# A change to a kernel

A Trainium2 kernel in raw Bass. Each change is traced through the code before it is run; then its result is given, and at the end why.

## The inputs

From the reference program:

~~~python
kernel_name = 'mk_decoder_postln_d1_seqx_r4_e0d5b6'
~~~

The reference program's inputs, by name, type and shape:

~~~text
x: float32 [2, 1024, 256]
ctx_1024: float32 [2, 77, 256]
mask_BxSxS2_ik1: int32 [2, 1024, 77]
L0_attn_Wq: float32 [256, 256]
L0_attn_Wk: float32 [256, 256]
L0_attn_Wv: float32 [256, 256]
L0_xattn_Wq: float32 [256, 256]
L0_xattn_bq: float32 [256]
L0_xattn_Wk: float32 [256, 256]
L0_xattn_bk: float32 [256]
L0_xattn_Wv: float32 [256, 256]
L0_xattn_bv: float32 [256]
L0_xattn_Wo: float32 [256, 256]
L0_xattn_bo: float32 [256]
L0_ffn_Wg: float32 [256, 8]
L0_ffn_bg: float32 [8]
L0_ffn_W1: float32 [8, 256, 512]
L0_ffn_b1: float32 [8, 512]
L0_ffn_W2: float32 [8, 512, 256]
L0_ffn_b2: float32 [8, 256]
L0_ffn_gamma: float32 [256]
L0_ffn_beta: float32 [256]
~~~

## The kernel

This version passes the check below. Parts that the changes do not touch are left out, as marked.

~~~python
from contextlib import ExitStack
import concourse.bass as bass
from concourse import mybir
ALU = mybir.AluOpType
ACT = mybir.ActivationFunctionType
AX_X = mybir.AxisListType.X
F32 = mybir.dt.float32
BF16 = mybir.dt.bfloat16
I32 = mybir.dt.int32
U32 = mybir.dt.uint32
P = 128
B, S, D = 2, 1024, 256
H, HD = 16, 16
SC = 77
NE, F = 8, 512
NT = B * S // P
C2 = D // P
TG = B * S // 512
GH = 4
NG = H // GH
NGRP = B * NG
KT = S // P
UNITS = 2 * NGRP
STEPS = KT * GH
VW = 32
PR = 8
EPS = 1e-5
INV4 = 0.25
MASKED = -4.0e9
NO_CAP = 3.0e38
SR = 4
FAR = 3
HALF = H // 2
VC = -(-HALF * SC // P)
VROWS = [min(P, HALF * SC - c * P) for c in range(VC)]
TURNS = [[(h, c) for c in range(VC - 1)] for h in range(2)] + [[(h, VC - 1) for h in range(2)]]
V_RUNS = []
for _h in range(HALF):
    _s = 0
    while _s < SC:
        _r = _h * SC + _s
        _n = min(SC - _s, P - _r % P)
        V_RUNS.append((_h, _s, _n, _r // P, _r % P))
        _s += _n
MAXROW = 96
KROWS = 98
AHEAD = 6
Q_BLOCKS = ((0, 0, 3), (48, 0, 2), (80, 0, 1))
# ... lines 49 to 55 stand in the diff
    with ExitStack() as ctx:
        def sb(name, shape, dt=F32):
            return ctx.enter_context(nc.sbuf_tensor(name, shape, dt))
        def sem(name):
            return ctx.enter_context(nc.semaphore(name))
        bank = [ctx.enter_context(nc.psum_tensor(f"bank{i}", [P, 512], F32)) for i in range(4, 8)]
        quad = ctx.enter_context(nc.psum_tensor("quad", [P, 4, 512], F32))
        bank = [quad[:, i, :] for i in range(4)] + [b[:, :] for b in bank]
        scratch = {w: nc.dram_tensor(f"{w}_parts", (2 * B, 3, HD, 2 * GH * S), BF16, kind="Internal").ap()
                   for w in "qk"}
        ident = sb("ident", [P, P])
        ident16 = sb("ident16", [P, P], BF16)
        block8 = sb("block8", [P, 8])
        iota8 = sb("iota8", [P, NE])
        w_in = {n: sb(n, [P, C2, D]) for n in ("wq", "wk", "wv", "cwq", "cwk", "cwv", "cwo")}
        xres = sb("xres", [P, NT, D])
        attn = sb("attn", [P, 4, 4, 4, GH * HD])
        acc = attn[:, :, :, :, :].rearrange("p a k q c -> p (a k q c)").rearrange("p (n d) -> p n d", d=D)
        stats = sb("stats", [P, NT, 6])
        lnv = sb("lnv", [P, 8, NT])
        ctxT = sb("ctxT", [P, C2, B * SC])
        k2T = sb("k2T", [P, 2, B * SC])
        kbd = sb("kbd", [P, B, 2, 8, SC])
        v2 = sb("v2", [SC, B, D])
        vbd = sb("vbd", [P, B, 2, VC, P])
        cap = sb("cap", [P, NT, SC])
        maski = cap[:, :, :].bitcast(I32)
        power = sb("power", [P, NT])
        rows = {n: sb(f"{n}_row", [P, D]) for n in ("cbv", "cbo", "gamma", "beta")}
        cbq, cbk = sb("cbq", [P, 2]), sb("cbk", [P, 2])
        wg = sb("wg", [P, C2, NE])
        bg = sb("bg", [P, NE])
        b1 = sb("b1", [P, NE, FC])
        one = sb("one", [P, 1])
        b1e = sb("b1e", [P, 2, FC])
        b2d = sb("b2d", [P, 4, D])
# ... lines 92 to 102 left out
        probs = sb1("probs", [P, PR, 512])
        rowmax = sb1("rowmax", [P, 2, 16])
        negparts = sb1("negparts", [P, 2, 32], BF16)
        negrows = sb1("negrows", [32, 2, P], BF16)
        outT = sb1("outT", [P, 512])
        rden = sb1("rden", [P, 16])
        first.close()
        w1raw = sb("w1raw", [P, C2, F])
        w2raw = sb("w2raw", [P, FC, D])
        w1 = [[sb(f"w1_{i}{j}", [P, C2, F], BF16) for j in "hl"] for i in range(2)]
        w2 = [[sb(f"w2_{i}{j}", [P, FC, D], BF16) for j in "hl"] for i in range(2)]
        x1 = sb("x1", [P, 4, D])
        x2T = sb("x2T", [P, C2, B * S])
        x2h = sb("x2h", [P, C2, B * S], BF16)
        x2l = sb("x2l", [P, C2, B * S], BF16)
        second = ctx.enter_context(ExitStack())
        def sb2(name, shape, dt=F32):
            return second.enter_context(nc.sbuf_tensor(name, shape, dt))
        x1T = sb2("x1T", [P, C2, 512])
        q2T = sb2("q2T", [P, 2, 512])
        sc2 = sb2("sc2", [P, SR, H, SC])
        max2 = sb2("max2", [P, SR, H])
        sum2 = sb2("sum2", [P, SR, H])
        inv2 = sb2("inv2", [P, SR, H])
        pT = sb2("pT", [P, 2, VC, 512])
        o2T = sb2("o2T", [P, 2, 512])
        second.close()
        logits = sb("logits", [P, NT, NE])
        top = sb("top", [P, NT, 8])
        topi = sb("topi", [P, NT, 8], U32)
        topf = sb("topf", [P, NT, 8])
        gw = sb("gw", [P, NT, 4])
        pick = sb("pick", [P, 2, NT, NE])
        gates = sb("gates", [P, NT, NE])
        gT = sb("gT", [P, P])
# ... lines 138 to 144 stand in the diff
        v_ready, v_done, v_zeroed = sem("v_ready"), sem("v_done"), sem("v_zeroed")
        ones_set = sem("ones_set")
        stack_loaded = [sem(f"stack_loaded{i}") for i in range(2)]
        vslot_loaded = [sem(f"vslot_loaded{i}") for i in range(2)]
        max_ready, max_taken = sem("max_ready"), sem("max_taken")
        neg_hi, neg_parts, neg_turned, neg_rows = map(sem, ("neg_hi", "neg_parts", "neg_turned", "neg_rows"))
        neg_loaded = sem("neg_loaded")
# ... lines 152 to 158 stand in the diff
        v2_placed, v2_zeroed = sem("v2_placed"), sem("v2_zeroed")
        q2_ready, q2_done = sem("q2_ready"), sem("q2_done")
        s2_ready, s2_taken, s2_max, s2_shifted, p2_exp = map(sem, ("s2_ready", "s2_taken", "s2_max", "s2_shifted", "p2_exp"))
        s2_summed, s2_recip, p2_done, p2_turned, pT_done = map(sem, ("s2_summed", "s2_recip", "p2_done", "p2_turned", "pT_done"))
        o2_ready, o2T_done = sem("o2_ready"), sem("o2T_done")
        y2_ready, y2_done = sem("y2_ready"), sem("y2_done")
        x2_done, x2_turned, x2T_done, x2h_done, x2l_done = map(sem, ("x2_done", "x2_turned", "x2T_done", "x2h_done", "x2l_done"))
        logits_ready, gap_done, gap_exp, stat_done, mom_done = map(sem, ("logits_ready", "gap_done", "gap_exp", "stat_done", "mom_done"))
        pool_chain, xb_done = sem("pool_chain"), sem("xb_done")
        gates_done, gates_turned, gT_done, bias_ready, acc_set = map(sem, ("gates_done", "gates_turned", "gT_done", "bias_ready", "acc_set"))
        w_fetched = [sem("w1_fetched"), sem("w2_fetched")]
        out_done = sem("out_done")
        w_split = sem("w_split")
        h_ready, hid_done, hh_done, hl_done = map(sem, ("h_ready", "hid_done", "hh_done", "hl_done"))
        e_ready, e_added = sem("e_ready"), sem("e_added")
        block = ctx.enter_context(nc.Block())
        ORDER = [(0, 0), (0, 1), (1, 0), (0, 2), (1, 1), (0, 3), (1, 2), (1, 3)]
        MOMENTS = [o for o in ORDER if o[1] < TG - 1]
        X1_BANK, Q2_BANK = [0, 6, 6, 6], [2, 6, 6, 6]
        DIVIDED = ((1,), (1, 2), (), (1,))
        START2 = (2, 3, 5)
        NORM2 = (5, 8, 12)
        QK_JOBS, V_JOBS = 4 * TG, 2 * TG
        QK_BANK = [4 + n % 2 for n in range(QK_JOBS)]
        V_BANK = [6 + m % 2 for m in range(V_JOBS)]
        def unit_slot(k):
            return (k // 2) % 2
        @block.sync
        def _(sp):
            sp.dma_start(w_in["wq"][:, :, :], t["wqT"].rearrange("(c p) n -> p c n", p=P)).then_inc(loaded["w_loaded"], 16)
            for g in range(TG):
                sp.dma_start(xT[:, :, g * 512:(g + 1) * 512],
                             t["xT"].rearrange("(c p) n -> p c n", p=P)[:, :, g * 512:(g + 1) * 512]).then_inc(xT_loaded[g], 16)
                if g == 0:
# ... lines 193 to 212 stand in the diff
                sp.wait_ge(parts_done, n + 1)
                for part in range(3):
                    layout = {"q": "d (h j s) -> h j d s", "k": "d (j h s) -> h j d s"}[w]
                    dst = scratch[w][b * 2 + half, part, :, :].rearrange(layout, h=2, s=512)[g % 2]
                    sp.dma_start(dst, parts[:, n % 3, part, :]).then_inc(parts_stored[n % 3], 16)
            def load_group(pair, slot):
                for row, part, n in Q_BLOCKS:
                    src = scratch["q"][bass.ds(pair, 1), part:part + n, :, :].rearrange("o r d (h g s) -> g (o r d) h s", h=2, g=2)[slot]
                    sp.dma_start(qstack[slot][row:row + n * HD, :, :, :].rearrange("p h j s -> p h (j s)"), src).then_inc(stack_loaded[slot], 16)
                for row, part, n in K_BLOCKS:
                    src = scratch["k"][bass.ds(pair, 1), part:part + n, :, :].rearrange("o r d (g s) -> g (o r d) s", g=2)[slot]
                    sp.dma_start(kstack[slot][row:row + n * HD, :, :].rearrange("p j s -> p (j s)"), src).then_inc(stack_loaded[slot], 16)
                sp.dma_start(vslot[slot][:, :, :, :].rearrange("p k j c -> p (k j c)"),
                             v_all[:, bass.ds(pair * 2 + slot, 1), :, :, :].rearrange("p o k j c -> p (o k j c)")).then_inc(vslot_loaded[slot], 16)
            def load_negmax(rows_done, k1):
                slot, half = unit_slot(k1), k1 % 2
                sp.wait_ge(neg_rows, rows_done)
                for part in range(2):
                    sp.dma_start(qstack[slot][MAXROW + part:MAXROW + part + 1, half, :, :],
                                 negrows[part * 16:part * 16 + 16, k1 % 2, :]).then_inc(neg_loaded, 16)
            for n in range(8):
                store_parts(n)
            for i in range(3):
# ... lines 236 to 243 stand in the diff
                sp.wait_ge(parts_stored[i], 48 * len(range(i, QK_JOBS, 3)))
            sp.wait_ge(v_done, V_JOBS)
            sp.wait_ge(v2_done, 1)
            sp.wait_ge(v2_zeroed, 1)
            for h, s0, n, c, row in V_RUNS:
                sp.dma_start(vbd[row:row + n, :, :, c, h * HD:(h + 1) * HD].rearrange("p b h d -> p (b h) d"),
                             v2[s0:s0 + n, :, :].rearrange("p b (h d) -> p (b h) d", h=2)[:, :, h * HD:(h + 1) * HD]).then_inc(v2_placed, 16)
            def sp_unit(it, k, last):
                u = it * 4 + k
                if not (last and k == 3):
                    load_negmax(u + 2, k + 1)
                if k % 2 == 1 and not last:
                    sp.wait_ge(probs_used, u * STEPS + (STEPS + PR))
                    load_group(it + 1, unit_slot(k))
# ... lines 258 to 263 stand in the diff
                    sp_unit(it, k, False)
            for k in range(4):
                sp_unit(3, k, True)
            for e in range(1, 3):
                sp.wait_ge(w_split, e * 5)
                fetch_expert(e)
            with sp.Fori(3, NE) as e:
                sp.wait_ge(w_split, e * 5)
                fetch_expert(e)
            out_v = t["out"].rearrange("(n p) d -> p n d", p=P)
            for n in range(NT):
                sp.wait_ge(out_done, n + 1)
                sp.dma_start(out_v[:, n, :], acc[:, n, :]).then_inc(out_stored, 16)
            sp.wait_ge(out_stored, 16 * NT)
        @block.tensor
        def _(pe):
            def project(g, between=lambda: None):
                pe.wait_ge(xT_loaded[g], 16)
                for job in range(4):
                    between()
                    n = 4 * g + job
                    if n == 0:
                        pe.wait_ge(loaded["w_loaded"], 48)
                    if n >= 2:
                        pe.wait_ge(rest_done, n - 1)
                    w = w_in[("wq", "wk")[job // 2]]
                    half = job % 2
                    for c in range(C2):
                        mm = pe.matmul(bank[QK_BANK[n]], w[:, c, half * P:half * P + P], xT[:, c, g * 512:g * 512 + 512],
                                       start=(c == 0), stop=(c == C2 - 1))
                    mm.then_inc(qk_ready, 1)
                for pair in range(2):
                    between()
                    m = 2 * g + pair
                    if m >= 2:
                        pe.wait_ge(v_done, m - 1)
# ... lines 300 to 304 left out
                    for i in range(2):
                        tok = g * 512 + (2 * pair + i) * P
                        for c in range(C2):
                            mm = pe.matmul(bank[V_BANK[m]][:, i * D:(i + 1) * D], xT[:, c, tok:tok + P], w_in["wv"][:, c, :],
                                           start=(c == 0), stop=(c == C2 - 1))
                    mm.then_inc(v_ready, 1)
            def max_pair(u, k, p, halves=(0, 1)):
                slot, half, j, qt = unit_slot(k), k % 2, p // 4, p % 4
                if 0 in halves:
                    pe.wait_ge(max_taken, u * 16 + p + 1)
                q = qstack[slot][0:MAXROW, half, j, qt * P:qt * P + P]
                for e in halves:
                    mm = pe.matmul(bank[2 * (p % 2) + e], q, kstack[slot][0:MAXROW, j, e * 512:e * 512 + 512],
                                   start=True, stop=True)
                if e == 1:
                    mm.then_inc(max_ready, 1)
            def turn_negmax(u, k, first=False):
                if first:
                    pe.wait_ge(v_done, V_JOBS - 2)
                else:
                    pe.wait_ge(o_normed, u)
                pe.wait_ge(neg_parts, u + 1)
                pe.transpose(bank[7].bitcast(BF16)[0:32, 0:P], negparts[:, k % 2, :], ident16[:, :]).then_inc(neg_turned, 1)
            def scores(u, k, i):
                slot, half, kt, j = unit_slot(k), k % 2, i // 4, i % 4
                pe.wait_ge(probs_ready, u * STEPS + i + 1)
                mm = pe.matmul(bank[4 + i % 2], kstack[slot][0:KROWS, j, kt * P:kt * P + P],
                               qstack[slot][0:KROWS, half, j, :], start=True, stop=True)
                mm.then_inc(scores_ready, 1)
                return mm
            def values(u, k, i):
                slot, kt, j = unit_slot(k), i // 4, i % 4
                pe.wait_ge(probs_ready, u * STEPS + i + 3)
                pe.matmul(bank[6][32 * j:32 * j + VW, :], vslot[slot][:, kt, j, :], probs[:, i % PR, :],
                          start=(kt == 0), stop=(kt == KT - 1), skip_group_check=True).then_inc(probs_used, 1)
# ... lines 340 to 346 stand in the diff
                                   start=(c == 0), stop=(c == C2 - 1))
            mm.then_inc(cross_ready, 1)
            for b in range(B):
                for c in range(C2):
                    mm = pe.matmul(bank[7][0:SC, b * D:(b + 1) * D], ctxT[:, c, b * SC:(b + 1) * SC], w_in["cwv"][:, c, :],
                                   start=(c == 0), stop=(c == C2 - 1))
            mm.then_inc(cross_ready, 1)
            pe.wait_ge(k2_done, 1)
            pe.wait_ge(v2_done, 1)
            pe.wait_ge(ones_set, 3)
            pe.wait_ge(stack_loaded[0], 16 * LOADS)
            early = [(0, p) for p in range(16)] + [(1, p) for p in range(AHEAD)]
            slices = [early[i * 3:i * 3 + 3] for i in range(6)] + [early[18:]]
            def next_pairs():
                for u, p in slices.pop(0):
                    if (u, p) == (1, 0):
                        turn_negmax(0, 0, first=True)
                    max_pair(u, u, p)
            project(TG - 1, next_pairs)
            next_pairs()
            pe.wait_ge(v_done, V_JOBS)
            pe.wait_ge(parts_done, QK_JOBS)
            pe.wait_ge(neg_loaded, 32)
            scores(0, 0, 0)
            scores(0, 0, 1)
            def turn_x1(g):
                pe.wait_ge(x1_done, g * 4 + 4)
                if g == 0:
                    pe.wait_ge(max_taken, UNITS * 16 + 2)
                elif g == 1:
                    pe.wait_ge(o_normed, UNITS + 1)
                elif g > 1:
                    pe.wait_ge(y2_done, g * 4 - 4)
                for c in range(C2):
                    for i in range(4):
                        tr = pe.transpose(bank[X1_BANK[g] + c][:, i * P:i * P + P], x1[:, i, c * P:c * P + P], ident[:, :])
                    tr.then_inc(x1_turned, 1)
            def project_q2(g, half):
                if half == 0:
                    pe.wait_ge(x1T_done, g * 2 + 2)
                for c in range(C2):
                    mm = pe.matmul(bank[Q2_BANK[g] + half], w_in["cwq"][:, c, half * P:half * P + P], x1T[:, c, :], start=(c == 0), stop=(c == C2 - 1))
# ... lines 389 to 426 left out
            def project_o2(g):
                pe.wait_ge(o2T_done, g * 2 + 2)
                for i in range(4):
                    for c in range(C2):
                        mm = pe.matmul(bank[6 + i // 2][:, (i % 2) * D:(i % 2 + 1) * D], o2T[:, c, i * P:i * P + P], w_in["cwo"][:, c, :],
                                       start=(c == 0), stop=(c == C2 - 1))
                    mm.then_inc(y2_ready, 1)
            def turn_x2(g):
# ... lines 435 to 439 left out
                for c in range(C2):
                    for i in range(4):
                        tr = pe.transpose(bank[6 + c][:, i * P:i * P + P], xres[:, 4 * g + i, c * P:c * P + P], ident[:, :])
# ... lines 443 to 446 left out
            def unit(it, k, last):
# ... lines 448 to 469 left out
                for m in range(KT):
# ... lines 471 to 483 left out
                    if last and k == 3:
                        if m == 0:
                            turn_x1(0)
                        elif m == 1:
                            for half in range(2):
                                project_q2(0, half)
                            pe.wait_ge(mask_step, MASK_STEPS)
# ... lines 491 to 539 left out
            def output(e, eo, g):
# ... lines 541 to 543 left out
                for i in range(4):
                    pe.wait_ge(e_added, n * 4 + i + 1)
                    terms = [(a, w, fc) for fc in range(FC) for a, w in ((hh, wh), (hl, wh), (hh, wl))]
                    for k, (a, w, fc) in enumerate(terms):
                        mm = pe.matmul(bank[4 + i][:, 0:D], a[:, g % 2, fc, i * P:i * P + P], w[:, fc, :], start=(k == 0), stop=(k == len(terms) - 1))
# ... lines 549 to 561 left out
            for n in range(NT):
                for c in range(C2):
                    mm = pe.matmul(bank[4][:, n * NE:(n + 1) * NE], x2T[:, c, n * P:n * P + P], wg[:, c, :], start=(c == 0), stop=(c == C2 - 1))
# ... lines 565 to 569 left out
            for n in range(NT):
# ... lines 571 to 573 left out
                mm = pe.matmul(bank[4 + q % 4][:, (n % 2) * D:(n % 2 + 1) * D], gT[row:row + 32, :], b2d[row:row + 32, n % 4, :], start=True, stop=True)
# ... lines 575 to 577 left out
            with pe.Fori(0, NE // 2 - 1) as e:
                expert_pair(e, False)
            expert_pair(NE // 2 - 1, True)
        @block.vector
        def _(dve):
# ... lines 583 to 590 left out
            for n in range(QK_JOBS - 4):
                split(n)
            dve.wait_ge(cross_ready, 2)
            dve.tensor_tensor(v2[:, :, :], bank[7][0:SC, :].rearrange("p (b d) -> p b d", b=B),
                              rows["cbv"][0:SC, :].rearrange("p (o d) -> p o d", o=1).to_broadcast([SC, B, D]), ALU.add).then_inc(v2_done, 1)
# ... lines 596 to 608 left out
            for i in range(7):
# ... lines 610 to 613 left out
                if i < 4:
                    split(QK_JOBS - 4 + i)
# ... lines 616 to 624 left out
            def start_moments(lo, hi):
# ... lines 626 to 634 left out
                link(dve.tensor_scalar(row[T1], row[T1], 1.0 / D, EPS, ALU.mult, ALU.add))
# ... lines 636 to 646 left out
            def add_attention(tiles):
                marks = {}
                for n in list(tiles) + [None]:
                    if n is not None:
                        b, h, q = n // 8, n // 4 % 2, n % 4
                        xv = xres[:, n, :].rearrange("p (g f c) -> p g f c", g=2, f=2)
                        marks[n] = mark(dve.tensor_tensor(xv, xv, attn_v[:, b, h, q], ALU.add))
                    for m in [m for m in marks if n is None or m < n]:
                        dve.wait_ge(chain, marks.pop(m))
                        bn = dve.bn_stats(stats[:, m, :], xres[:, m, :])
                return bn
            attn_v = attn[:, :, :, :, :].rearrange("p (b g) (f h) q c -> p b h q g f c", b=B, h=2)
            def norm_tile(out, n, src=xres):
                return dve.tensor_scalar(out, src[:, bass.ds(n, 1), :].rearrange("p o d -> p (o d)"),
                                         lnv[:, MEAN, bass.ds(n, 1)], lnv[:, RSTD, bass.ds(n, 1)], ALU.subtract, ALU.mult)
            def norm_x1(g):
# ... lines 663 to 665 left out
                for i in range(4):
                    n = g * 4 + i
                    dve.tensor_scalar(x1[:, i, :], xres[:, n, :], lnv[:, MEAN, n:n + 1], lnv[:, RSTD, n:n + 1],
                                      ALU.subtract, ALU.mult).then_inc(x1_done, 1)
            def take(n):
# ... lines 671 to 673 left out
                dve.tensor_tensor(sc2[:, n % SR, :, :].rearrange("p (e h) s -> p e h s", e=4),
                                  quad[:, :, 0:4 * SC].rearrange("p e (h s) -> p e h s", s=SC),
                                  cap[:, n:n + 1, :].rearrange("p o (u s) -> p o u s", u=1).to_broadcast([P, 4, 4, SC]),
# ... lines 677 to 683 left out
                dve.reciprocal(inv2[:, n % SR, :], sum2[:, n % SR, :]).then_inc(s2_recip, 1)
            def residual2(g):
                dve.wait_ge(x1b_done, 4 * g + 4)
                for i in range(5):
                    n = 4 * g + i
                    if i < 4:
                        dve.wait_ge(y2_ready, (n | 1) + 1)
                        dve.tensor_tensor(xres[:, n, :], bank[6 + i // 2][:, (i % 2) * D:(i % 2 + 1) * D], xres[:, n, :], ALU.add).then_inc(y2_done, 1)
                    if i:
                        dve.wait_ge(y2_done, n)
                        bn = dve.bn_stats(stats[:, n - 1, :], xres[:, n - 1, :])
                return bn
            def norm_x2(g):
                for n in range(4 * g, 4 * g + 4):
                    dve.tensor_scalar(xres[:, n, :], xres[:, n, :], lnv[:, MEAN, n:n + 1], lnv[:, RSTD, n:n + 1],
                                      ALU.subtract, ALU.mult).then_inc(x2_done, 1)
            def low_x2(g, c):
                dve.wait_ge(x2h_done, g * 2 + c + 1)
                dve.tensor_tensor(x2l[:, c, g * 512:g * 512 + 512], bank[6 + c], x2h[:, c, g * 512:g * 512 + 512],
                                  ALU.subtract).then_inc(x2l_done, 1)
            def unit(it, k, last):
                u = it * 4 + k
                if not (last and k == 3):
                    for p in range(AHEAD, 16):
                        reduce_max(u + 1, k + 1, p)
                    negate(u + 1, k + 1)
                if not (last and k + 2 > 3):
                    for p in range(AHEAD):
                        reduce_max(u + 2, k + 2, p)
                if last and k == 3:
                    dve.wait_ge(mask_step, MASK_STEPS)
                    take(0)
                    take(1)
                    sum_probs(0)
                    take(2)
# ... lines 719 to 725 stand in the diff
                    moments(0, KT)
                    norm_x1(0)
                sums = bank[7].rearrange("p (q j c) -> p q j c", q=4, c=VW)
                dve.wait_ge(o_turned, u + 2)
                dve.reciprocal(rden[:, :].rearrange("p (q j) -> p q j", q=4), sums[:, :, :, HD]).then_inc(o_recip, 1)
                dve.wait_ge(o_recip, u + 1)
                inv = rden[:, :].rearrange("p (q j o) -> p q j o", q=4, o=1).to_broadcast([P, 4, GH, HD])
                dst = attn[:, bass.ds(it, 1), k, :, :].rearrange("p o q (j d) -> p (o q) j d", d=HD)
                dve.tensor_tensor(dst, sums[:, :, :, 0:HD], inv, ALU.mult).then_inc(o_normed, 1)
            with dve.Fori(0, 3) as it:
                for k in range(4):
                    unit(it, k, False)
            for k in range(4):
                unit(3, k, True)
            for n in range(NT):
                g, i = n // 4, n % 4
                for m in DIVIDED[i]:
                    if 1 < n + m < NT:
                        sum_probs(n + m)
                if n == 4:
                    root_moments(KT, NT)
                    norm_x1(2)
                if i == 0 and g:
                    bn = residual2(g - 1)
                if n + FAR < NT:
                    take(n + FAR)
                if n < 4:
                    bn = add_attention(range(KT + 2 * n, KT + 2 * n + 2))
                    if n == 3:
                        link(bn)
                        start_moments(KT, NT)
                if i == 3 and g == 1:
                    norm_x1(3)
                if n - 1 in NORM2:
                    j = NORM2.index(n - 1)
# ... lines 761 to 775 left out
            link(dve.tensor_tensor(logits[:, :, :], bank[4][:, 0:NT * NE].rearrange("p (n e) -> p n e", e=NE),
                                   bg[:, :].rearrange("p (o e) -> p o e", o=1).to_broadcast([P, NT, NE]), ALU.add))
# ... lines 778 to 785 left out
            for j in range(2):
                eq = dve.tensor_tensor(pick[:, j, :, :], iota8[:, :].rearrange("p (o e) -> p o e", o=1).to_broadcast([P, NT, NE]),
                                       topf[:, :, j:j + 1].to_broadcast([P, NT, NE]), ALU.is_equal)
# ... lines 789 to 792 left out
            for j in range(2):
                pk = dve.tensor_tensor(pick[:, j, :, :], pick[:, j, :, :], gw[:, :, 2 + j:3 + j].to_broadcast([P, NT, NE]), ALU.mult)
# ... lines 795 to 808 left out
            def add_expert(e, eo, g):
                n = (e * 2 + eo) * TG + g
                for i in range(4):
# ... lines 812 to 814 left out
                    dve.scalar_tensor_tensor(acc[:, g * 4 + i, :], bank[4 + i][:, 0:D],
# ... lines 816 to 837 left out
            def first_norm(g):
# ... lines 839 to 842 left out
                for n in tiles:
                    ins = dve.scalar_tensor_tensor(acc[:, n, :], acc[:, n, :], lnv[:, MEAN, n:n + 1], rows["gamma"][:, :], ALU.subtract, ALU.mult)
                link(ins)
                for n in tiles:
                    ins = dve.scalar_tensor_tensor(acc[:, n, :], acc[:, n, :], lnv[:, RSTD, n:n + 1], xres[:, n, :], ALU.mult, ALU.add)
# ... lines 848 to 851 left out
                for n in range(4 * g, 4 * g + 4):
                    dve.tensor_scalar(acc[:, n, :], acc[:, n, :], lnv[:, MEAN, n:n + 1], lnv[:, RSTD, n:n + 1],
                                      ALU.subtract, ALU.mult).then_inc(out_done, 1)
            def finish(g):
                dve.wait_ge(e_added, 4 * (NE - 1) * TG + 4 * g + 8)
                group_stats(g)
                if g:
                    first_norm(g - 1)
                if g > 1:
                    last_norm(g - 2)
            for q in range(NT // 2):
                dve.wait_ge(bias_ready, q + 1)
                dve.tensor_tensor(acc[:, 2 * q:2 * q + 2, :], bank[4 + q % 4].rearrange("p (n d) -> p n d", d=D),
                                  xres[:, 2 * q:2 * q + 2, :], ALU.add).then_inc(acc_set, 1)
            split_hidden(0, 0, 0)
            dve.wait_ge(acc_set, NT // 2)
            with dve.Fori(0, NE // 2 - 1) as e:
                expert_pair(e, False)
            expert_pair(NE // 2 - 1, True)
            first_norm(TG - 1)
            for g in range(TG - 2, TG):
                last_norm(g)
        @block.scalar
        def _(act):
            def high(n):
                act.wait_ge(qk_ready, n + 1)
                if n >= 3:
                    act.wait_ge(parts_stored[n % 3], 48 * (n // 3))
                act.activation(parts[:, n % 3, 0, :], bank[QK_BANK[n]], ACT.Copy).then_inc(hi_done, 1)
            def keep_values(m):
                act.wait_ge(v_ready, m + 1)
                g, pair = m // 2, m % 2
                for i in range(2):
                    tile = 4 * g + 2 * pair + i
                    b, kt = tile // KT, tile % KT
# ... lines 887 to 892 stand in the diff
                    act.wait_ge(cross_ready, 1)
                    for half in range(2):
                        cp = act.activation(k2T[:, half, :], bank[6][:, half * B * SC:(half + 1) * B * SC], ACT.Identity, bias=cbk[:, half:half + 1])
                    cp.then_inc(k2_done, 1)
                for job in range(4):
                    high(4 * g + job)
                keep_values(2 * g)
                keep_values(2 * g + 1)
            def exps(u, k, i):
                n = u * STEPS + i
                act.wait_ge(scores_ready, n + 1)
                act.wait_ge(probs_used, n + 1)
                act.activation(probs[:, i % PR, :], bank[4 + i % 2], ACT.Exp, scale=INV4).then_inc(probs_ready, 1)
            def exp2(n):
                act.wait_ge(s2_shifted, n + 1)
                act.activation(sc2[:, n % SR, :, :], sc2[:, n % SR, :, :], ACT.Exp, scale=INV4).then_inc(p2_exp, 1)
            def keep_turned(n):
                g, i = n // 4, n % 4
                if i == 0 and g:
                    act.wait_ge(o2_ready, 2 * g)
                for j, chunks in enumerate(TURNS):
                    m = 3 * n + j
                    act.wait_ge(p2_turned, m + 1)
                    (half, c), k = chunks[0], len(chunks)
                    rows_ = VROWS[c]
                    dst = pT[0:rows_, half, c:c + k, i * P:i * P + P] if j < 2 else pT[0:rows_, :, c, i * P:i * P + P]
                    act.activation(dst, bank[4 + m % 2][0:rows_, 0:k * P].rearrange("p (k q) -> p k q", q=P), ACT.Copy).then_inc(pT_done, 1)
            def keep_x1T(g):
                for c in range(C2):
                    act.wait_ge(x1_turned, g * 2 + c + 1)
                    if g:
                        act.wait_ge(q2_ready, g * 2)
                    act.activation(x1T[:, c, :], bank[X1_BANK[g] + c], ACT.Copy).then_inc(x1T_done, 1)
            def keep_q2(g):
                for half in range(2):
# ... lines 928 to 930 left out
                    act.activation(q2T[:, half, :], bank[Q2_BANK[g] + half], ACT.Identity, bias=cbq[:, half:half + 1]).then_inc(q2_done, 1)
# ... lines 932 to 976 left out
            def relu(e, eo, g):
                n = (e * 2 + eo) * TG + g
                for fc in range(FC):
# ... lines 980 to 984 left out
                    act.activation(hid[:, fc, :], bank[fc], ACT.Relu, bias=b1e[:, eo, fc:fc + 1]).then_inc(hid_done, 1)
# ... lines 986 to 988 left out
            act.activation(gw[:, :, 1], gw[:, :, 0], ACT.Exp).then_inc(gap_exp, 1)
            for g in range(1, TG):
                relu(0, 0, g)
            for g in range(TG):
                relu(0, 1, g)
            with act.Fori(1, NE // 2) as e:
                for eo in range(2):
                    for g in range(TG):
                        relu(e, eo, g)
        @block.gpsimd
        def _(pool):
            pool.memset(v_all[:, :, :, :, HD:HD + 1], 1.0).then_inc(v_zeroed, 1)
            pool.wait_ge(v_zeroed, 1)
            pool.memset(v_all[:, :, :, :, HD + 1:VW], 0.0).then_inc(v_zeroed, 1)
            pool.wait_ge(v_zeroed, 2)
            for i in range(2):
                pool.memset(kstack[i][MAXROW:P, :, :], 1.0).then_inc(ones_set, 1)
                pool.wait_ge(ones_set, i + 1)
            pool.memset(credit[:, 0:1], 0.0).then_inc(max_taken, 2)
            pool.wait_ge(max_taken, 2)
            pool.memset(credit[:, 1:2], 0.0).then_inc(probs_ready, 2)
            pool.wait_ge(probs_ready, 2)
            pool.memset(credit[:, 2:3], 0.0).then_inc(probs_used, PR)
            pool.wait_ge(probs_used, PR)
            pool.wait_ge(loaded["const_loaded"], 16)
            pool.tensor_copy(ident16[:, :], ident[:, :]).then_inc(ones_set, 1)
            for i, (s_, k_) in enumerate(((o_copied, 1), (o_turned, 1), (o_normed, 1),
                           (hid_done, FC),
                           (e_added, 4), (e_ready, EC), (hl_done, FC))):
                pool.wait_ge(ones_set, 3 + i)
                pool.memset(credit[:, 3:4], 0.0).then_inc(s_, k_)
                pool.wait_ge(s_, k_)
                pool.memset(credit[:, 4:5], 0.0).then_inc(ones_set, 1)
            count = [0]
            def step(ins):
# ... lines 1024 to 1030 stand in the diff
            pool.memset(credit[:, 5:6], 0.0).then_inc(v2_zeroed, 1)
            step(pool.tensor_scalar(cap[:, :, :], maski[:, :, :], 0.0, -NO_CAP, ALU.is_equal, ALU.mult))
            step(pool.tensor_scalar(cap[:, :, :], cap[:, :, :], NO_CAP, MASKED, ALU.add, ALU.add))
            pool.wait_ge(k2_done, 1)
            for b in range(B):
                for half in range(2):
                    step(pool.tensor_tensor(kbd[:, b, half, :, :],
                                            k2T[:, half, b * SC:(b + 1) * SC].rearrange("p (o s) -> p o s", o=1).to_broadcast([P, 8, SC]),
                                            block8[:, :].rearrange("p (h o) -> p h o", o=1).to_broadcast([P, 8, SC]), ALU.mult))
            assert count[0] == MASK_STEPS
            def split_weights(e, eo):
                m = e * 2 + eo
                pool.wait_ge(e_ready, m * 16 + (EC - 16))
                for k, (raw, w) in enumerate(((w1raw, w1), (w2raw, w2))):
                    pool.wait_ge(w_fetched[k], m * 16 + 16)
                    pool.tensor_tensor(w[eo][0][:, :, :], raw[:, :, :], one[:, :].rearrange("p (a b) -> p a b", a=1).to_broadcast(list(raw.shape)), ALU.mult).then_inc(w_split, 1)
                    if k == 0:
# ... lines 1048 to 1054 stand in the diff
                pool.tensor_tensor(lnv[:, 5, lo:hi], lnv[:, 1, lo:hi], power[:, lo:hi], ALU.pow).then_inc(root_done, 1)
            def add_bias2(n):
                pool.wait_ge(x1_done, n // 4 * 4 + 4)
                pool.tensor_tensor(xres[:, n, :], x1[:, n % 4, :], rows["cbo"][:, :], ALU.add).then_inc(x1b_done, 1)
            def over_heads(v):
                return v.rearrange("p (h o) -> p h o", o=1).to_broadcast([P, H, SC])
            def shift(n):
                pool.wait_ge(s2_max, n + 1)
                sc = sc2[:, n % SR, :, :]
                pool.tensor_tensor(sc, sc, over_heads(max2[:, n % SR, :]), ALU.subtract).then_inc(s2_shifted, 1)
            def divide(n):
                pool.wait_ge(s2_recip, n + 1)
                sc = sc2[:, n % SR, :, :]
                pool.tensor_tensor(sc, sc, over_heads(inv2[:, n % SR, :]), ALU.mult).then_inc(p2_done, 1)
            root(1, 0, KT)
            for n in range(4):
                add_bias2(n)
            shift(0)
            shift(1)
            divide(0)
            shift(2)
            divide(1)
            for n in range(NT):
                g, i = n // 4, n % 4
                for m in DIVIDED[i]:
                    if 1 < n + m < NT:
                        divide(n + m)
                if n + FAR < NT:
                    shift(n + FAR)
                if n == 3:
                    root(2, KT, NT)
                if n in NORM2:
                    j = NORM2.index(n)
                    root(3 + j, 4 * j, 4 * j + 4)
                if n + 4 < NT:
                    add_bias2(n + 4)
# ... lines 1091 to 1093 left out
            pool.tensor_tensor(xres[:, :, :], xres[:, :, :], rows["beta"][:, :].rearrange("p (o d) -> p o d", o=1).to_broadcast([P, NT, D]),
                               ALU.add).then_inc(xb_done, 1)
            with pool.Fori(1, NE // 2) as e:
# ... lines 1097 to 1103 left out
            def moments(k, g):
# ... lines 1105 to 1113 left out
                link(pool.tensor_scalar(b, b, 1.0 / D, EPS, ALU.mult, ALU.add))
# ... lines 1115 to 1126 left out
def kernel(**inputs):
# ... lines 1128 to 1130 left out
    x = np.ascontiguousarray(inputs["x"]).reshape(B * S, D)
    def a(name):
        return np.ascontiguousarray(inputs[name])
    b2d = np.zeros((P, 4, D), np.float32)
    for n in range(NT):
        b2d[n * NE:(n + 1) * NE, n % 4] = a("L0_ffn_b2")
    arrays = {
        "ctxT": np.ascontiguousarray(a("ctx_1024").reshape(B * SC, D).T), "mask": a("mask_BxSxS2_ik1").reshape(B * S, SC),
        "cwq": a("L0_xattn_Wq"), "cwk": a("L0_xattn_Wk"), "cwv": a("L0_xattn_Wv"), "cwo": a("L0_xattn_Wo"),
        "cbq": a("L0_xattn_bq"), "cbk": a("L0_xattn_bk"), "cbv": a("L0_xattn_bv"), "cbo": a("L0_xattn_bo"),
        "wg": a("L0_ffn_Wg"), "bg": a("L0_ffn_bg"), "w1": a("L0_ffn_W1"), "b1": a("L0_ffn_b1"),
        "w2": a("L0_ffn_W2"), "b2d": b2d, "gamma": a("L0_ffn_gamma"), "beta": a("L0_ffn_beta"),
# ... lines 1143 to 1147 left out
        "block8": np.repeat(np.eye(8, dtype=np.float32), HD, axis=0),
        "iota8": np.tile(np.arange(NE, dtype=np.float32), (P, 1)),
# ... lines 1150 to 1152 left out
    t["out"] = nc.dram_tensor("out_y", (B * S, D), F32, kind="ExternalOutput").ap()
    build(nc, t)
    r = run(nc, [{f"in_{n}": a for n, a in arrays.items()}], core_ids=[0])
    return r.results[0]["out_y"].reshape(B, S, D)
~~~

## The check

Each version is built for the chip and then run in the instruction-level simulator with its race detector on. The run must end, and the outputs must be finite and agree with the reference within bounds. A version can fail by a data race, a semaphore race, a deadlock, NaN or inf, wrong values, a read of memory that it has not written, or a refusal by the build. The simulator fills memory that was never written with NaN and refuses most reads of bytes that still belong to an earlier tile.

## Change 1, to the kernel above

~~~diff
--- before.py
+++ after.py
@@ -49,7 +49,8 @@
 K_BLOCKS = ((0, 0, 1), (16, 0, 1), (32, 0, 1), (48, 1, 1), (64, 1, 1), (80, 2, 1))
 EC = 17
 MASK_STEPS = 9
-LATE = 17
+SOON = 13
+LATE = 6
 LOADS = len(Q_BLOCKS) + len(K_BLOCKS)
 FC = F // P
 def build(nc, t):
@@ -138,7 +139,7 @@
         hid = sb("hid", [P, 4, 512])
         hh = sb("hh", [P, 2, FC, 512], BF16)
         hl = sb("hl", [P, 2, FC, 512], BF16)
-        loaded = {n: sem(n) for n in ("w_loaded", "const_loaded", "x_loaded")}
+        loaded = {n: sem(n) for n in ("w_loaded", "const_loaded", "soon_loaded", "late_loaded")}
         xT_loaded = [sem(f"xT_loaded{i}") for i in range(TG)]
         qk_ready, hi_done, rest_done, mid_done, parts_done = map(sem, ("qk_ready", "hi_done", "rest_done", "mid_done", "parts_done"))
         parts_stored = [sem(f"parts_stored{i}") for i in range(3)]
@@ -152,7 +153,7 @@
         scores_ready, probs_ready, probs_used = map(sem, ("scores_ready", "probs_ready", "probs_used"))
         o_copied, o_turned, o_recip, o_normed = map(sem, ("o_copied", "o_turned", "o_recip", "o_normed"))
         out_stored = sem("out_stored")
-        mask_loaded, mask_step, kbd_done = sem("mask_loaded"), sem("mask_step"), sem("kbd_done")
+        mask_step = sem("mask_step")
         cross_ready, k2_done, v2_done = sem("cross_ready"), sem("k2_done"), sem("v2_done")
         chain, y1_done, root_wanted, root_done = map(sem, ("chain", "y1_done", "root_wanted", "root_done"))
         x1_done, x1_turned, x1T_done, x1b_done = map(sem, ("x1_done", "x1_turned", "x1T_done", "x1b_done"))
@@ -193,20 +194,15 @@
                     for n in ("wk", "wv"):
                         sp.dma_start(w_in[n][:, :, :], t[n + "T"].rearrange("(c p) n -> p c n", p=P)).then_inc(loaded["w_loaded"], 16)
                     sp.dma_start(ident[:, :], t["ident"]).then_inc(loaded["const_loaded"], 16)
-            late = [(w_in[n][:, :, :], t[n].rearrange("(c p) n -> p c n", p=P)) for n in ("cwq", "cwk", "cwv", "cwo")]
-            late += [(ctxT[:, :, :], t["ctxT"].rearrange("(c p) n -> p c n", p=P)),
-                     (block8[:, :], t["block8"]), (iota8[:, :], t["iota8"]),
-                     (cbq[:, :], t["cbq"].rearrange("(h p) -> p h", p=P)), (cbk[:, :], t["cbk"].rearrange("(h p) -> p h", p=P)),
-                     (wg[:, :, :], t["wg"].rearrange("(c p) n -> p c n", p=P)),
-                     (bg[:, :], t["bg"].rearrange("(o n) -> o n", o=1).to_broadcast([P, NE])),
-                     (b1[:, :, :], t["b1"].rearrange("e (c p) -> p e c", p=P)), (b2d[:, :, :], t["b2d"])]
-            late += [(rows[n][:, :], t[n].rearrange("(o n) -> o n", o=1).to_broadcast([P, D])) for n in ("cbv", "cbo", "gamma", "beta")]
-            assert len(late) == LATE
-            with nc.allow_non_contiguous_dma(reason="small bias vectors go over the partitions"):
-                for dst, src in late:
-                    sp.dma_start(dst, src).then_inc(loaded["x_loaded"], 16)
-            sp.dma_start(maski[:, :, :], t["mask"].rearrange("(n p) s -> p n s", p=P)).then_inc(mask_loaded, 16)
-            sp.dma_start(xres[:, :, :], t["x"].rearrange("(n p) d -> p n d", p=P)).then_inc(loaded["x_loaded"], 16)
+            def load_late():
+                late = [(w_in[n][:, :, :], t[n].rearrange("(c p) n -> p c n", p=P)) for n in ("cwq", "cwo")]
+                late += [(b2d[:, :, :], t["b2d"]), (b1[:, :, :], t["b1"].rearrange("e (c p) -> p e c", p=P)),
+                         (maski, t["mask"].rearrange("(n p) s -> p n s", p=P)),
+                         (xres[:, :, :], t["x"].rearrange("(n p) d -> p n d", p=P))]
+                assert len(late) == LATE
+                with nc.allow_non_contiguous_dma(reason="the small bias of the experts goes over the partitions"):
+                    for dst, src in late:
+                        sp.dma_start(dst, src).then_inc(loaded["late_loaded"], 16)
             def store_parts(n):
                 g, job = n // 4, n % 4
                 w, half, b = "qk"[job // 2], job % 2, g // 2
@@ -236,8 +232,10 @@
                 sp.wait_ge(parts_stored[i], 48 * len(range(i, 8, 3)))
             sp.wait_ge(v_done, 4)
             load_group(0, 0)
+            for n in range(8, 12):
+                store_parts(n)
             load_group(0, 1)
-            for n in range(8, QK_JOBS):
+            for n in range(12, QK_JOBS):
                 store_parts(n)
             load_negmax(1, 0)
             for i in range(3):
@@ -258,6 +256,7 @@
             def fetch_expert(e):
                 sp.dma_start(w1raw[:, :, :], t["w1"][bass.ds(e, 1), :, :].rearrange("o (c p) f -> p (o c) f", p=P)).then_inc(w_fetched[0], 16)
                 sp.dma_start(w2raw[:, :, :], t["w2"][bass.ds(e, 1), :, :].rearrange("o (c p) f -> p (o c) f", p=P)).then_inc(w_fetched[1], 16)
+            load_late()
             fetch_expert(0)
             with sp.Fori(0, 3) as it:
                 for k in range(4):
@@ -340,7 +339,7 @@
             for g in range(TG - 1):
                 project(g)
             pe.wait_ge(v_done, V_JOBS - 2)
-            pe.wait_ge(loaded["x_loaded"], 16 * (LATE + 1))
+            pe.wait_ge(loaded["soon_loaded"], 16 * SOON)
             for half in range(2):
                 for c in range(C2):
                     mm = pe.matmul(bank[6][:, half * B * SC:(half + 1) * B * SC], w_in["cwk"][:, c, half * P:half * P + P], ctxT[:, c, :],
@@ -719,7 +718,7 @@
                     norm_x1(1)
                     sum_probs(1)
                 if last and k == 2:
-                    dve.wait_ge(loaded["x_loaded"], 16 * (LATE + 1))
+                    dve.wait_ge(loaded["late_loaded"], 16 * LATE)
                     dve.wait_ge(v_done, V_JOBS)
                     dve.wait_ge(o_normed, 2 * KT // 2 + 1)
                     link(add_attention(range(KT)))
@@ -887,6 +886,17 @@
                     cp = act.activation(v_all[:, b * NG:(b + 1) * NG, kt, :, 0:HD],
                                         bank[V_BANK[m]][:, i * D:(i + 1) * D].rearrange("p (g j d) -> p g j d", g=NG, d=HD), ACT.Copy)
                 cp.then_inc(v_done, 1)
+            soon = [(w_in[n][:, :, :], t[n].rearrange("(c p) n -> p c n", p=P)) for n in ("cwk", "cwv")]
+            soon += [(ctxT[:, :, :], t["ctxT"].rearrange("(c p) n -> p c n", p=P)),
+                     (block8[:, :], t["block8"]), (iota8[:, :], t["iota8"]),
+                     (cbq[:, :], t["cbq"].rearrange("(h p) -> p h", p=P)), (cbk[:, :], t["cbk"].rearrange("(h p) -> p h", p=P)),
+                     (wg[:, :, :], t["wg"].rearrange("(c p) n -> p c n", p=P)),
+                     (bg[:, :], t["bg"].rearrange("(o n) -> o n", o=1).to_broadcast([P, NE]))]
+            soon += [(rows[n][:, :], t[n].rearrange("(o n) -> o n", o=1).to_broadcast([P, D])) for n in ("cbv", "cbo", "gamma", "beta")]
+            assert len(soon) == SOON
+            with nc.allow_non_contiguous_dma(reason="small bias vectors go over the partitions"):
+                for dst, src in soon:
+                    act.dma_start(dst, src).then_inc(loaded["soon_loaded"], 16)
             act.wait_ge(v_zeroed, 2)
             for g in range(TG):
                 if g == TG - 1:
@@ -1024,7 +1034,7 @@
                 ins.then_inc(mask_step, 1)
                 count[0] += 1
                 pool.wait_ge(mask_step, count[0])
-            pool.wait_ge(mask_loaded, 16)
+            pool.wait_ge(loaded["late_loaded"], 16 * LATE)
             step(pool.memset(one[:, :], 1.0))
             step(pool.memset(power[:, :], -0.5))
             step(pool.memset(vbd[:, :, :, :, :], 0.0))
@@ -1048,7 +1058,6 @@
                         pool.tensor_copy(b1e[:, eo, :].rearrange("p (o c) -> p o c", o=1), b1[:, bass.ds(m, 1), :]).then_inc(w_split, 1)
                     pool.wait_ge(w_split, m * 5 + (2, 4)[k])
                     pool.tensor_tensor(w[eo][1][:, :, :], raw[:, :, :], w[eo][0][:, :, :], ALU.subtract).then_inc(w_split, 1)
-            pool.wait_ge(loaded["x_loaded"], 16 * (LATE + 1))
             split_weights(0, 0)
             def root(k, lo, hi):
                 pool.wait_ge(root_wanted, k)
~~~

### Trace

1. The diff, hunk by hunk.
   - Constants: `LATE` 17 becomes 6, and `SOON = 13` is new.
   - Semaphores: `x_loaded` is replaced by `soon_loaded` and `late_loaded`; `mask_loaded` and `kbd_done` go.
   - SP: the load block before the stores becomes `def load_late()`, holding cwq, cwo, b2d, b1, maski and xres.
   - SP: stores 8 to 11 move in front of `load_group(0, 1)`.
   - SP: `load_late()` is called just before `fetch_expert(0)`.
   - PE: the wait before the cross projections becomes `soon_loaded` at 208.
   - DVE: at `last and k == 2` the wait becomes `late_loaded` at 96.
   - ACT: thirteen `act.dma_start` are issued before `act.wait_ge(v_zeroed, 2)`.
   - Pool: the `mask_loaded` wait becomes `late_loaded` at 96, and the `x_loaded` wait before `split_weights(0, 0)` is removed.

2. Counts. The soon list is cwk, cwv (2), ctxT, block8, iota8, cbq, cbk, wg, bg (7), and four rows (4), which makes 13. The full value is 208. The late list is 2 + 2 + 1 + 1 = 6, with full value 96. Together they hold 19 transfers, as 17 + mask + xres did. Both asserts hold, and every printed wait asks for a full total, so no partial DMA count is relied on.

3. Is every soon tensor ordered before its reader? PE waits `soon_loaded` and then reads cwk, cwv and ctxT. ACT reads cbk after `cross_ready`, which PE increments after that wait. DVE reads `rows["cbv"]` after `cross_ready` 2, and later iota8, bg and gamma. Pool reads block8 after `pool.wait_ge(k2_done, 1)`, and `k2_done` follows `cross_ready`; cbo and beta come later on Pool. cbq on ACT and wg on PE are also later than these waits. The chain closes for all thirteen.

4. Is every late tensor ordered before its reader? DVE waits `late_loaded` 96 before `add_attention` touches xres. PE reads cwq in `project_q2` after `x1T_done`, which comes from `x1_turned` and `x1_done`, behind that DVE wait. cwo follows `o2T_done`, later still. Pool reads maski and b1 after its own 96 wait, so the removed wait before `split_weights(0, 0)` loses nothing. b2d is read by PE at the gate bias, after it has consumed x1. Data ordering is sound, provided that the transfers are issued.

5. Reordered stores. Job n has g = n // 4 and b = g // 2, so n = 8 to 11 give g = 2, b = 1, and write scratch rows 2 and 3. `load_group(0, 1)` reads row `pair` 0, written by b = 0, half = 0. The preceding `parts_stored` waits cover n < 8: 3, 3 and 2 stores of 48. The regions are disjoint. `store_parts(8..11)` waits `parts_done` up to 12, which needs projection g = 2. That depends on `rest_done` and `v_done`, not on slot 1. Of the stack loads, PE's first part waits only on `stack_loaded[0]`, already issued. No stall arises here.

6. ACT's new DMAs stand in front of its first waits and need nothing from another engine. DMAs issued from ACT are a hardware-generated path in the Trainium skill's DMA page, and none casts a dtype. The small transposed biases stand under `allow_non_contiguous_dma`. Their destinations are the persistent tensors `sb(...)`. `maski` is already an access pattern, from `cap[:, :, :].bitcast(I32)`, so dropping its slice is legal.

7. Now the place where the late DMAs are issued. SP's top-level order after the stores is:
   - `load_negmax(1, 0)`
   - three waits on `parts_stored`
   - `sp.wait_ge(v_done, V_JOBS)`
   - `sp.wait_ge(v2_done, 1)`
   - `sp.wait_ge(v2_zeroed, 1)`
   - the `V_RUNS` transfers into vbd
   - `load_late()`
   - `fetch_expert(0)`

   Between the `v2_zeroed` wait and `load_late()` only transfers and function definitions stand. What raises `v2_zeroed`?

8. Pool's order is: the credit memsets, then `pool.wait_ge(loaded["late_loaded"], 16 * LATE)`, then `step(pool.memset(one...))`, `step(power)`, `step(pool.memset(vbd..., 0.0))`, and only then `pool.memset(credit[:, 5:6], 0.0).then_inc(v2_zeroed, 1)`. That is the only printed increment of `v2_zeroed`. It is on Pool's one instruction stream, behind the wait for 96.

9. Values by hand. `late_loaded` starts at 0. Its only increments are the six in `load_late()`, whose only call is after SP's `v2_zeroed` wait. Pool stops with `late_loaded` = 0 against 96. SP, if it gets that far, stops with `v2_zeroed` = 0 against 1. Each waits for an instruction behind the other's wait. Before the change, `mask_loaded` was raised by a DMA issued ahead of `store_parts(0)`, so Pool passed it with no help from the later SP code.

10. Could another engine break the cycle? ACT and DVE issue nothing on `late_loaded`, and ACT's list raises `soon_loaded` only. The left-out lines cannot alter the printed order on SP: the relevant SP sequence is wholly visible from the stores to the loop. Timing does not matter either, because both waits are static and the first increments lie behind them.

11. How do the others end? SP never reaches `sp_unit`, so `load_negmax(2, 1)` is never issued and stack rows for unit 1 stay unfilled. PE, ACT and DVE run through part of unit 0 and the maxima, then starve on `neg_loaded` or credits. The early waits that unit 0 needs do not depend on Pool's mask steps: `ones_set` and the credits come before Pool's wait, and `k2_done` and `v2_done` come from ACT and DVE. The work done before the stall uses the orderings closed in steps 3 and 5, so no earlier race or unwritten read is visible.

12. Weighing. Data ordering, counts and operand legality close. One fault is certain on every schedule: SP waits `v2_zeroed` before issuing the late loads, and Pool waits for all late loads before zeroing vbd and raising `v2_zeroed`. No printed fault competes with it earlier. The forecast is a hang, with SP and Pool waiting on each other.

Verdict before the run: it deadlocks (chance of passing: 2 in 100).

### Result

The version deadlocked.

~~~text
DeadlockException: Deadlock detected!
simulate(): machine quiescent with 15 timeline(s) still parked — deadlock:
  Core 0: SP waits for PL, PL waits for SP.
  The program has branches, so an instruction said to be still to come may never run.
  Core 0: SP is stuck at I-157 (DMACopy, kernel.py:247): v2_zeroed (Sem152) is 0 and must be >= 1. PL I-8285 (Memset, kernel.py:1041) would add 1, but comes 3 instructions after I-8279, where PL is stuck.
  Core 0: PL is stuck at I-8279 (Memset, kernel.py:1038): late_loaded (Sem103
~~~

## Trying a fix

Steps 8 and 9 found it: SP I-157 needs `v2_zeroed` at 1, and PL I-8279 waits on `late_loaded` before I-8285 can raise it; the message is cut there. The repair must zero `vbd` before Pool's 96 wait; moving that wait keeps SP's late loads late.

~~~diff
--- before.py
+++ after.py
@@ -1035,9 +1035,9 @@
                 count[0] += 1
                 pool.wait_ge(mask_step, count[0])
-            pool.wait_ge(loaded["late_loaded"], 16 * LATE)
             step(pool.memset(one[:, :], 1.0))
             step(pool.memset(power[:, :], -0.5))
             step(pool.memset(vbd[:, :, :, :, :], 0.0))
             pool.memset(credit[:, 5:6], 0.0).then_inc(v2_zeroed, 1)
+            pool.wait_ge(loaded["late_loaded"], 16 * LATE)
             step(pool.tensor_scalar(cap[:, :, :], maski[:, :, :], 0.0, -NO_CAP, ALU.is_equal, ALU.mult))
             step(pool.tensor_scalar(cap[:, :, :], cap[:, :, :], NO_CAP, MASKED, ALU.add, ALU.add))
~~~

The memsets of `one`, `power` and `vbd` read nothing loaded late, so Pool raises `v2_zeroed` unaided; SP then issues all six transfers and Pool gets its 96. The first reads of `maski` and `b1` still follow that wait, and `MASK_STEPS` stays 9. The remaining risk is a fault hidden behind the hang, such as a left-out reader of a moved load; the printed readers close, so a pass is likely. Chance of passing: 88 in 100.

The patched version passed the check.

The run confirms that moving the wait ends the hang; the patched version was not run on a chip. It cures the fault and gives up no part of the change. "Pool raises `v2_zeroed` unaided" is too strong: `pool.wait_ge(loaded["const_loaded"], 16)` comes first, and SP issues that DMA early. "The repair must zero `vbd` before Pool's 96 wait" is too strong as well: calling `load_late()` before `sp.wait_ge(v2_zeroed, 1)` would also break the cycle, untried.

## Why change 1 failed

Rule, from the code and the message: a wait never ends if every instruction that raises its semaphore sits behind a wait that this wait holds back. Before the change, Pool waited there on the mask's DMA, which SP issued ahead of all its stores.

A chip would hang too: both waits and both issue orders are in the program, and the Trainium skill's page "Debugging Trainium Hangs" names unsatisfiable semaphore waits as a cause. Not run on a chip.

The trace in hindsight. The forecast of a hang was right. Steps 7 to 9 decided it, and they hold.

Step 11's claim that the others "starve on `neg_loaded` or credits" rests on left-out lines of PE's `unit`; the message as printed names only SP and PL as waiting on each other. The patched version keeps the split load lists, the reordered stores and the ACT DMAs, so its pass bears out the conclusions of steps 3 to 6 for the check, though no run tested those hunks alone.

To carry over. When DMAs are moved later on the issuing queue, list the waits now in front of them, and for each engine that waits on their semaphore check whether it, or another engine that it holds up, raises one of those only after that wait.
